# A change to a kernel

A Trainium2 kernel in raw Bass. Each change is traced through the code before it is run; then its result is given, and at the end why.

## The inputs

From the reference program:

~~~python
kernel_name = 'mk_seq_preln_d1_jaxref_r8_b07d44'
~~~

The reference program's inputs, by name, type and shape:

~~~text
L0_attn_hidden_states: float32 [1, 1024, 512]
L0_attn_w_q: float32 [512, 4096]
L0_attn_w_k: float32 [512, 1024]
L0_attn_w_v: float32 [512, 1024]
L0_attn_w_o: float32 [4096, 512]
L0_attn_w_lq: float32 [512, 128]
L0_attn_w_lk: float32 [128, 4096]
L0_attn_w_lv: float32 [512, 4096]
L0_attn_w_lo: float32 [4096, 512]
L0_ffn_W: float32 [512, 512]
L0_ffn_b: float32 [512]
L0_ffn_A: float32 [8, 16, 512]
L0_ffn_B: float32 [8, 512, 16]
L0_ffn_router_W: float32 [8, 512]
L0_ffn_router_b: float32 [8]
~~~

## The kernel

This version passes the check below. Parts that the changes do not touch are left out, as marked.

~~~python
from contextlib import ExitStack
import numpy as np
import concourse.bass as bass
from concourse import mybir
F32 = mybir.dt.float32
F32R = mybir.dt.float32r
ALU = mybir.AluOpType
ACT = mybir.ActivationFunctionType
AX = mybir.AxisListType
P = 128
S, D = 1024, 512
H, KVH, HD = 32, 8, 128
E, R, O = 8, 16, 512
GROUP = H // KVH
NT, ND = S // P, D // P
CH = 512
TPC = CH // P
HALF = HD // 2
THETA = 10000.0
SCALE = 1.0 / float(np.sqrt(HD))
EPS = 1e-5
LORA_SCALING = 32 / 16
Q_START, Q_STOP = 34 + 72 + 1, S - 1
MASKED = -3.0e38
RING = 3
WINDOWS = [(0, 0), (0, 1), (1, 0), (1, 1)]
NW = len(WINDOWS)
BLOCKS = [TPC * (c + 1) for _, c in WINDOWS]
BLOCK0 = [sum(BLOCKS[:w]) for w in range(NW)]
BPH = sum(BLOCKS)
TILE_SLOTS = [[0, 1, 1, 2], [1, 2, 4, 6], [0, 0, 1, 1], [3, 4, 5, 6]]
# ... lines 32 to 46 left out
ROPE = ("Q", "K", "LK")
def number_pieces():
    at, dve_at, n, m = {}, {}, 0, 0
    for hh in range(GROUP):
        for w in range(NW):
            for s, (name, _) in sorted(pieces_of(w, hh, True).items()):
                at[hh, w, s] = n
                n += 1
                if name not in ROPE:
                    dve_at[hh, w, s] = m
                    m += 1
    return at, n, dve_at, m
X_AT, XPG, FREE_AT, FREES_PER_GROUP = number_pieces()
X_BEFORE = 10
FREES_BEFORE = 6
ROPES_BEFORE = 4
ROPES_PER_GROUP = 2 * (2 * GROUP + 1)
VTS_PER_GROUP = 2 * (GROUP + 1)
LOADS_BEFORE = 6
LOADS_PER_GROUP = 5 * GROUP + 2
C_T, C_PV, C_OS, C_OL = 1, 3, 2, 1
def p_offset(c, t):
    return P * sum(TPC * c + k + 1 for k in range(t))
def block_columns(c, j):
    return P * max(0, j - TPC * c)
def attn_ffn_kernel(nc, x_in, w_q, w_k, w_v, w_o, w_lq, w_lk, w_lv, w_out_latent, W, b, A, B, router_W, router_b,
                    cos_in, sin_in, mask_in, ident_in, pick_in,
                    averaged_in, out, inverses):
    with ExitStack() as ctx:
        def sb(name, shape, dt=F32):
            return ctx.enter_context(nc.sbuf_tensor(name, shape, dt))
        def pair(name, shape):
            return sb(name + "_hi", shape, F32R), sb(name + "_lo", shape, F32R)
        def sem(name):
            return ctx.enter_context(nc.semaphore(name))
        cos = sb("cos", [P, S])
        sin = sb("sin", [P, S])
# ... lines 84 to 88 left out
        QT = pair("QT", [P, 2, S])
        KT = pair("KT", [P, S])
        LKT = pair("LKT", [P, S])
        V = pair("V", [P, NT, HD])
        LV = pair("LV", [P, NT, HD])
        vT = sb("vT", [P, S])
        probs = [sb(f"probs{c}", [P, p_offset(c, TPC)]) for c in range(2)]
        PT = pair("PT", [P, 2, CH])
        PTD = pair("PTD", [P, 2 * P])
        OT = pair("OT", [P, 2, S])
        o_raw = sb("o_raw", [P, 2, CH])
        inv_b = sb("inv_b", [P, 2, CH])
        rot_half = sb("rot_half", [P, 2, CH])
        rot = sb("rot", [P, RING, CH])
        Wq = pair("Wq", [P, ND, HD])
        Wk = pair("Wk", [P, ND, HD])
        Wv = pair("Wv", [P, ND, HD])
        Wlv = pair("Wlv", [P, ND, HD])
        Wlk = pair("Wlk", [P, HD])
        Wo = pair("Wo", [P, D])
        Wlo = pair("Wlo", [P, D])
# ... lines 110 to 116 left out
        scores = [ctx.enter_context(nc.psum_tensor(f"scores{i}", [P, 2, CH], F32)) for i in range(2)]
        bankT = [ctx.enter_context(nc.psum_tensor(f"bankT{i}", [P, CH], F32)) for i in range(2)]
        bankO = ctx.enter_context(nc.psum_tensor("bankO", [P, CH], F32))
        bankX = ctx.enter_context(nc.psum_tensor("bankX", [P, CH], F32))
        banksX = [bankX[:, :], scores[1][:, 1, :]]
        x_loaded, w_loaded = [sem("x_loaded0"), sem("x_loaded1")], [sem("w_loaded0"), sem("w_loaded1")]
        consts_loaded = sem("consts_loaded")
        ident_loaded, ffn_loaded, router_loaded = sem("ident_loaded"), sem("ffn_loaded"), sem("router_loaded")
        out_stored = sem("out_stored")
        scored, transposed, pv_done, x_ready = sem("scored"), sem("transposed"), sem("pv_done"), sem("x_ready")
        row_maxed, pt_lo, x_free, o_scaled, inverted = (sem("row_maxed"), sem("pt_lo"), sem("x_free"),
                                                        sem("o_scaled"), sem("inverted"))
        dve_step, act_step = sem("dve_step"), sem("act_step")
        exped, pt_hi, w_hi, rope_hi, o_hi, v_hi = (sem("exped"), sem("pt_hi"), sem("w_hi"), sem("rope_hi"),
                                                   sem("o_hi"), sem("v_hi"))
        inverses_stored, inverses_loaded = sem("inverses_stored"), sem("inverses_loaded")
        rope_raw, rope_half, rope_cos = sem("rope_raw"), sem("rope_half"), sem("rope_cos")
        rope_sum, rope_lo, o_lo, w_lo, cleared = (sem("rope_sum"), sem("rope_lo"), [sem("o_lo0"), sem("o_lo1")], sem("w_lo"),
                                                  sem("cleared"))
# ... lines 136 to 140 left out
        def block_no(g, hh, w, j):
            return (g * GROUP + hh) * BPH + BLOCK0[w] + j
        def unit_no(g, hh, w):
            return (g * GROUP + hh) * NW + w
        def n_out_low(g, hh, kind):
            return (g * GROUP + hh) * 2 + kind + 1 + C_OL
        def n_transposed(g, hh, w, j):
            return block_no(g, hh, w, j) + 1 + C_T
        def n_piece(g, hh, w, s):
            skipped = 8 if isinstance(g, int) and g == KVH - 1 and (hh, w) == (GROUP - 1, NW - 1) else 0
            return g * XPG + (X_BEFORE + X_AT[hh, w, s] + 1 - skipped)
        def n_free(g, hh, w, s):
            skipped = 4 if isinstance(g, int) and g == KVH - 1 and (hh, w) == (GROUP - 1, NW - 1) else 0
            return g * FREES_PER_GROUP + (FREES_BEFORE + FREE_AT[hh, w, s] + 1 - skipped)
        def piece_bank(hh, w, s, more):
            return sorted(pieces_of(w, hh, more)).index(s) % 2 if w in (1, 3) else 0
        def bank_x_taken(eng, g, hh, w, s, last):
            bank = piece_bank(hh, w, s, not (last and hh == GROUP - 1))
            ahead = [(h2, w2, s2, name) for h2, w2, more in windows(g, last) for s2, name in
                     sorted(pieces_of(w2, h2, more).items())
                     if (h2, w2, s2) < (hh, w, s) and piece_bank(h2, w2, s2, more) == bank]
            if bank and not (ahead and ahead[-1][:2] == (hh, w)):
                eng.wait_ge(row_maxed, tiles_made(g, hh, w))
                return
            if not ahead:
                eng.wait_ge(x_free, g * FREES_PER_GROUP + FREES_BEFORE)
                return
            h2, w2, s2, (name, n) = ahead[-1]
            if name in ROPE:
                eng.wait_ge(rope_raw, rope_no(g, h2, name, n) + 1)
            else:
                eng.wait_ge(x_free, n_free(g, h2, w2, s2))
        def rope_no(g, hh, name, n):
            base = g * ROPES_PER_GROUP + (ROPES_BEFORE + 4 * hh)
            return base + {"LK": 0, "K": 2, "Q": 4 if hh == GROUP - 1 else 2}[name] + n
        def vt_no(g, hh, name, n):
            return g * VTS_PER_GROUP + (2 + 2 * hh + {"LVT": 0, "VT": 2}[name] + n)
        def load_no(g, hh, name):
            order = (["Wk", "Wv"] if hh == GROUP - 1 else []) + ["Wq", "Wo", "Wlo", "Wlk", "Wlv"]
            return g * LOADS_PER_GROUP + (LOADS_BEFORE + 5 * hh + order.index(name))
        def n_latent_load(g, hh, name):
            before = g * LOADS_PER_GROUP + (LOADS_BEFORE + 5 * hh)
            return before - (1 if name == "Wlk" else 0)
        def tiles_made(g, hh, w):
            return TPC * (unit_no(g, hh, w) + 1)
        def last_block(g, hh, w):
            return block_no(g, hh, w, BLOCKS[w] - 1)
        def windows(g, last):
            for hh in range(GROUP):
                for w in range(NW):
                    yield hh, w, not (last and hh == GROUP - 1)
        def ring_slot(hh, w, j):
            ahead = sum(BLOCKS[k] - 1 for k in range(w)) + j
            return None if j == BLOCKS[w] - 1 else ahead % 2
        def pt_place(half, hh, w, j):
            slot = ring_slot(hh, w, j)
            if slot is None:
                return PTD[half][:, P:2 * P]
            return PT[half][:, slot, block_columns(WINDOWS[w][1], j):CH]
        def tile_view(ap, c):
            return ap if c == 0 else ap.rearrange("p (a n) -> p a n", a=2)
        def tile_bank(n, c, width):
            return scores[n % 2][:, 0, 0:width] if c == 0 else scores[n % 2][:, :, 0:width // 2]
        def prob_tile(c, t):
            width = P * (TPC * c + t + 1)
            return probs[c][:, p_offset(c, t):p_offset(c, t) + width]
        n_ffn_loads = 4 + ND
        W_raw = [(cos, sin)[k // 2][:, k % 2 * D:(k % 2 + 1) * D] for k in range(ND)]
        A_raw = vT[:, 0:D]
        B_raw = vT[:, D:2 * D].rearrange("p (k c) -> p k c", k=ND)
        rw_raw = rot[0:E, 0, :]
        WT = [h[:, :, :].rearrange("p a b -> p (a b)").rearrange("p (k n) -> p k n", k=ND) for h in QT]
        AT = [h[:, 0:CH].rearrange("p (k n) -> p k n", k=ND) for h in LKT]
        BT = [h[:, 0:O] for h in KT]
# ... lines 215 to 219 left out
        tT = lqT
        xsum = rot_half[:, 0, 0:ND]
        soft = rot_half[:, 0, 64:64 + 8 * E].rearrange("p (k e) -> p k e", e=E)
        four = [scores[k // 2][:, k % 2, :] for k in range(4)]
        N_JOBS = ND + 3
        block = ctx.enter_context(nc.Block())
        @block.sync
        def _(sp):
            def load_x(half):
                tiles = slice(half * TPC, (half + 1) * TPC)
                sp.dma_start(acc[:, tiles, :], x_in[0, half * CH:(half + 1) * CH, :].rearrange("(i p) d -> p i d", p=P))\
                    .then_inc(x_loaded[half], 16)
            def load(no, slot, src):
                if not (isinstance(no, int) and no < 2):
                    sp.wait_ge(w_lo, no - 1)
                width = CH if len(src.shape) == 3 or src.shape[1] == CH else HD
                place = stage[:, slot, 0:width]
                if len(src.shape) == 3:
                    place = place.rearrange("p (k n) -> p k n", k=ND)
                sp.dma_start(place, src).then_inc(w_loaded[slot], 16)
            def columns(w, at):
                return w[:, bass.ds(at, HD)].rearrange("(k p) n -> p k n", p=P)
# ... lines 242 to 250 left out
            def spread_inverses(g, hh, w):
                unit, c = unit_no(g, hh, w), WINDOWS[w][1]
                sp.wait_ge(inverted, unit + 1)
                sp.dma_start(inverses[w % 2].rearrange("(p t) -> p t", p=P), rinv[:, c, :]).then_inc(inverses_stored, 16)
                sp.wait_ge(inverses_stored, 16 * (unit + 1))
                sp.wait_ge(o_scaled, unit - 1 + C_OS)
                sp.dma_start(inv_b[:, w % 2, :], inverses[w % 2].rearrange("(a n) -> a n", a=1).broadcast_to([P, CH]))\
                    .then_inc(inverses_loaded, 16)
            def group_of_heads(g, last):
                for hh in range(GROUP):
# ... lines 261 to 263 left out
                    def fetch(name, src):
                        no = load_no(g, hh, name)
                        load(no, load_no(0, hh, name) % 2, src)
# ... lines 267 to 274 left out
                    if not more:
                        for k, src in enumerate((w_o[bass.ds(here, HD), :], w_out_latent[bass.ds(here, HD), :])):
                            load(load_no(g, hh, "Wk") + k, (load_no(0, hh, "Wk") + k) % 2, src)
                        spread_inverses(g, hh, 1)
                        sp.wait_ge(rope_lo, rope_no(g, hh, "LK", 1) + 1)
                        for k, table in enumerate((cos, sin)):
                            sp.dma_start(table[:, :].rearrange("p (k n) -> p k n", k=2),
                                         W[2 * k * P:2 * (k + 1) * P, :].rearrange("(k p) n -> p k n", p=P))\
                                .then_inc(ffn_loaded, 16)
                        sp.dma_start(rw_raw, router_W).then_inc(ffn_loaded, 16)
                        sp.wait_ge(x_ready, n_piece(g, hh, 1, 5))
                        sp.dma_start(A_raw, A.rearrange("e r d -> (e r) d")).then_inc(ffn_loaded, 16)
                        for k in range(ND):
# ... lines 288 to 315 left out
        def _(pe):
            def mm3(place, left, right, start, stop):
                pe.matmul(place, left[1], right[0], start=start, stop=False)
                pe.matmul(place, left[0], right[1], start=False, stop=False)
                return pe.matmul(place, left[0], right[0], start=False, stop=stop)
            def both(pair_, *index):
                return [h[index] for h in pair_]
            ALL = slice(None)
            def normalised_transpose(made, i):
                pe.wait_ge(xn_made, made + i + 1)
                if i >= 2:
                    pe.wait_ge(xt_lo, made + i - 1)
                for k in range(ND):
                    mm = pe.transpose(bankT[i % 2][:, k * P:(k + 1) * P],
                                      o_raw[:, i % 2, k * P:(k + 1) * P], ident[:, :])
                mm.then_inc(xt_ready, 1)
            def project(weights, n, bank=0, place=None):
                for k in range(ND):
                    mm = mm3(banksX[bank] if place is None else place, both(weights, ALL, k, ALL), both(xnT, ALL, k, slice(n * CH, n * CH + CH)),
                             k == 0, k == ND - 1)
                return mm
            def value_transposes(n, bank=0):
                for i in range(TPC):
                    mm = pe.transpose(banksX[bank][:, i * P:(i + 1) * P],
                                      vT[:, (n * TPC + i) * P:(n * TPC + i + 1) * P], ident[:, :])
                return mm
            def out_tile(c, i, bank=0):
                rows = slice((TPC * c + i) * P, (TPC * c + i + 1) * P)
                mm3(banksX[bank], both(OT, ALL, 0, rows), both(Wo, ALL, ALL), True, False)
                return mm3(banksX[bank], both(OT, ALL, 1, rows), both(Wlo, ALL, ALL), False, True)
# ... lines 346 to 360 left out
            def transpose_block(g, hh, w, j):
                c = WINDOWS[w][1]
                no = block_no(g, hh, w, j)
                if not (isinstance(no, int) and no < 2):
                    pe.wait_ge(pt_lo, no - 1)
                for t in range(max(0, j - TPC * c), TPC):
                    if j == 0:
                        pe.wait_ge(exped, tiles_made(g, hh, w) - TPC + t + 1)
                    at = p_offset(c, t) + j * P
                    mm = pe.transpose(bankT[j % 2][:, t * P:(t + 1) * P],
                                      probs[c][:, at:at + P], ident[:, :])
                mm.then_inc(transposed, 1)
            def pv_block(g, hh, w, j):
# ... lines 374 to 384 left out
                mm.then_inc(pv_done, 1)
            def piece(g, hh, w, s, name, n):
                bank_x_taken(pe, g, hh, w, s, g_last[0])
                bank = piece_bank(hh, w, s, not (g_last[0] and hh == GROUP - 1))
                if name == "LK":
                    pe.wait_ge(w_lo, n_latent_load(g, hh, "Wlk"))
                    mm = mm3(bankX[:, :], both(Wlk, ALL, ALL), both(lqT, ALL, slice(n * CH, n * CH + CH)), True, True)
                elif name == "LV":
                    pe.wait_ge(w_lo, n_latent_load(g, hh, "Wlv"))
                    mm = project(Wlv, n, bank)
                elif name in ("LVT", "VT"):
                    mm = value_transposes(n, bank)
                elif name == "Q":
                    pe.wait_ge(w_lo, load_no(g, hh, "Wq") + 1)
                    mm = project(Wq, n, bank)
                elif name == "K":
                    pe.wait_ge(w_lo, load_no(g, hh, "Wk") + 1)
                    mm = project(Wk, n, bank)
                elif name == "V":
                    pe.wait_ge(w_lo, load_no(g, hh, "Wv") + 1)
                    mm = project(Wv, n, bank)
                elif name == "OUT0":
                    pe.wait_ge(w_lo, out_weights(g, hh, g_last[0]))
                    pe.wait_ge(o_lo[0], n_out_low(g, hh, 1))
                    mm = out_tile(0, n, bank)
                else:
                    pe.wait_ge(o_lo[1], n_out_low(g, hh, 0) - 1)
                    mm = out_tile(1, n, bank)
                mm.then_inc(x_ready, 1)
            def ffn_transpose(n):
                if n == 0:
# ... lines 416 to 419 left out
                for m in range(ND):
                    if n < ND + 2:
                        src = (W_raw[m][:, n * P:(n + 1) * P] if n < ND else A_raw[:, m * P:(m + 1) * P] if n == ND
                               else B_raw[:, m, :])
                        mm = pe.transpose(four[n % 3][:, m * P:(m + 1) * P], src, ident[:, :])
                    else:
                        mm = pe.transpose(four[n % 3][:, m * E:(m + 1) * E], rw_raw[:, m * P:(m + 1) * P],
                                          ident[0:E, 0:E])
                mm.then_inc(f_ready, 1)
            g_last = [False]
            def out_weights(g, hh, last):
                if last and hh == GROUP - 1:
                    return load_no(g, hh, "Wk") + 2
                return load_no(g, hh, "Wlo") + 1
            def group_of_heads(g, last):
                g_last[0] = last
                for hh, w, more in windows(g, last):
                    nw, nhh = (w + 1) % NW, hh + (w == NW - 1)
                    def next_transposes(j):
                        if nhh < GROUP:
                            transpose_block(g, nhh, nw, j)
                        elif more:
                            transpose_block(g + 1, 0, 0, j)
                    for s in range(BLOCKS[w]):
                        if more or w < NW - 1:
                            for t in range(TPC):
# ... lines 446 to 448 left out
                                if t == 0 and w in (1, 2):
                                    pe.wait_ge(rope_lo, rope_no(g, hh, "LK", w - 1) + 1)
                                if t == 0 and w == 3:
                                    pe.wait_ge(rope_lo, rope_no(g, hh, "Q", 0) + 1)
                                if t == 0 and w == 0:
                                    pe.wait_ge(rope_lo, rope_no(g, hh, "LK", 0))
                                if t == 1 and w == 0:
                                    pe.wait_ge(x_free, g * FREES_PER_GROUP + FREES_BEFORE if hh == 0 else
                                               n_free(g, hh - 1, 3, 7))
                                if t == 1 and w == 2:
                                    pe.wait_ge(x_free, n_free(g, hh, 1, 7))
                                score_tile(no, t % 2, nhh, WINDOWS[nw][0], WINDOWS[nw][1], t)
                        if s in pieces_of(w, hh, more):
                            piece(g, hh, w, s, *pieces_of(w, hh, more)[s])
                        if w == NW - 1 and not more and s < N_JOBS:
                            ffn_transpose(s)
                        if s + 2 < BLOCKS[w]:
                            transpose_block(g, hh, w, s + 2)
                        if s == 0 and w in (0, 2):
                            if w == 2:
                                pe.wait_ge(x_free, n_free(g, hh, 1, 5))
                            elif hh == 0:
                                pe.wait_ge(x_free, g * FREES_PER_GROUP + FREES_BEFORE)
                        if s == BLOCKS[w] - 1:
                            next_transposes(0)
                        pv_block(g, hh, w, s)
                    next_transposes(1)
            pe.sem_inc(transposed, C_T)
            pe.sem_inc(pv_done, C_PV)
            pe.wait_ge(ident_loaded, 16)
            for i in range(TPC):
                normalised_transpose(0, i)
            places = (Wq, Wk, Wlv, Wv)
            for n in range(2):
                for x, weights in enumerate(places):
                    if n == 0:
                        pe.wait_ge(w_lo, x + 1)
                        pe.wait_ge(xt_lo, TPC)
                    elif x == 0:
                        pe.wait_ge(xt_lo, NT)
                    if n:
                        pe.wait_ge(*((rope_raw, x + 1) if x < 2 else (x_free, x - 1)))
                    project(weights, n, place=four[x]).then_inc(x_ready, 1)
                    if n == 0 and x < 2:
                        normalised_transpose(0, TPC + 2 * x)
                        normalised_transpose(0, TPC + 2 * x + 1)
            pe.wait_ge(rope_raw, 4)
            pe.wait_ge(rope_lo, 2)
            for t in range(TPC):
                if t == 1:
                    pe.wait_ge(x_free, 3)
                score_tile(t, t % 2, 0, 0, 0, t)
            for n in range(2):
                pe.wait_ge(x_free, 4)
                value_transposes(n, n).then_inc(x_ready, 1)
            transpose_block(0, 0, 0, 0)
            transpose_block(0, 0, 0, 1)
            with pe.Fori(0, KVH - 1) as g:
                group_of_heads(g, False)
            group_of_heads(KVH - 1, True)
            for n in range(TPC):
                pe.wait_ge(x_free, n_free(KVH - 1, GROUP - 1, 3, 7) + n - 1)
                if n == 0:
                    pe.wait_ge(o_lo[1], 2 * H + C_OL)
                out_tile(1, n, n % 2).then_inc(x_ready, 1)
            def tail_tile(i):
                if i == 0:
                    pe.wait_ge(pt_lo, H * BPH)
                    pe.wait_ge(router_loaded, 16 * 4)
                    pe.wait_ge(x_free, n_free(KVH - 1, GROUP - 1, 3, 7) + TPC)
                normalised_transpose(NT, i)
                for k in range(ND):
                    mm = pe.matmul(bankX[:, k:k + 1], o_raw[:, i % 2, k * P:(k + 1) * P], averaged[:, i:i + 1],
                                   start=(i + k == 0), stop=(i + k == NT + ND - 2))
                mm.then_inc(xt_used, 1)
            def y_bank(n):
                if n >= 4:
                    pe.wait_ge(y_added, n - 3)
                return four[n % 4]
            def base_tile(i):
                place = y_bank(i)
                if i == 0:
                    pe.wait_ge(f_lo, N_JOBS)
                pe.wait_ge(xt_lo, NT + i + 1)
                for k in range(ND):
                    mm = mm3(place, both(xnT, ALL, k, slice(i * P, (i + 1) * P)), both(WT, ALL, k, ALL), k == 0, k == ND - 1)
                mm.then_inc(y_ready, 1)
            def inner(n, place):
                for k in range(ND):
                    mm = mm3(place[:, :], both(AT, ALL, k, ALL), both(xnT, ALL, k, slice(n * CH, n * CH + CH)), k == 0,
                             k == ND - 1)
                mm.then_inc(f_ready, 1)
# ... lines 541 to 561 left out
        def _(act):
            def copy(place, src):
                return act.activation(place, src, ACT.Copy)
            def root(step, half):
                t = slice(half * TPC, (half + 1) * TPC)
                act.wait_ge(dve_step, 2 * step + 1)
                act.activation(std[:, 1, t], std[:, 0, t], ACT.Sqrt).then_inc(act_step, 1)
            def normalised_hi(made, tiles):
                for i in tiles:
                    act.wait_ge(xt_ready, made + i + 1)
                    copy(xnT[0][:, :, i * P:(i + 1) * P], bankT[i % 2][:, :].rearrange("p (k n) -> p k n", k=ND))\
                        .then_inc(xt_hi, 1)
            def weights_hi(no, slot, per_slot, places):
                act.wait_ge(w_loaded[slot], 16 * per_slot)
                place = places[0]
                src = stage[:, slot, 0:HD if places is Wlk else CH]
                if len(place.shape) == 3:
                    copy(place[:, :, :], src.rearrange("p (k n) -> p k n", k=ND)).then_inc(w_hi, 1)
                else:
                    copy(place[:, :], src).then_inc(w_hi, 1)
            def ffn_high(n):
                if n == 0:
                    act.wait_ge(scored, H * NW * TPC)
                act.wait_ge(f_ready, n + 1)
                src = four[n % 3]
                if n < ND:
                    copy(WT[0][:, n, :], src).then_inc(f_hi, 1)
                elif n == ND:
                    copy(AT[0], src.rearrange("p (k n) -> p k n", k=ND)).then_inc(f_hi, 1)
                else:
                    copy(BT[0], src).then_inc(f_hi, 1)
            def fetched(g, hh, name, places, at=None):
                no = load_no(0, hh, name) if at is None else at
                weights_hi(None, no % 2, g * (LOADS_PER_GROUP // 2) + (no // 2 + 1), places)
            def rope_take(n_x, no, slot, bank=0):
                if not (isinstance(no, int) and no < RING):
                    act.wait_ge(rope_lo, no - (RING - 1))
                act.wait_ge(x_ready, n_x)
                copy(rot[:, slot, :], banksX[bank] if isinstance(bank, int) else bank).then_inc(rope_raw, 1)
            def rope_high(no, slot, place):
                act.wait_ge(rope_sum, no + 1)
                copy(place, rot[:, slot, :]).then_inc(rope_hi, 1)
            def value_high(n_x, place, n, bank=0):
                act.wait_ge(x_ready, n_x)
                copy(place[:, n * TPC:(n + 1) * TPC, :], banksX[bank].rearrange("p (k n) -> p k n", k=TPC))\
                    .then_inc(v_hi, 1)
            def exp_tile(no, c, t):
                act.wait_ge(row_maxed, no + 1)
                act.activation(prob_tile(c, t), prob_tile(c, t), ACT.Exp, bias=nmax[:, c, t:t + 1], scale=-1.0,
                               accum_out=rsum[:, c, t:t + 1]).then_inc(exped, 1)
            def block_hi(g, hh, w, j):
                no = block_no(g, hh, w, j)
                c = WINDOWS[w][1]
                if not (isinstance(no, int) and no == 0):
                    ahead = 2 if (j < 2 or j == BLOCKS[w] - 1) else 1
                    act.wait_ge(pv_done, no - ahead + C_PV)
                else:
                    act.wait_ge(cleared, 1)
                act.wait_ge(transposed, n_transposed(g, hh, w, j))
                copy(pt_place(0, hh, w, j), bankT[j % 2][:, block_columns(c, j):CH]).then_inc(pt_hi, 1)
            highs = [{(0, 3): ("LK", 0), (1, 0): ("LK", 1), (3, 1): ("Q", 0), (3, 3): ("Q", 1)} for _ in range(GROUP)]
            highs[GROUP - 1].update({(2, 3): ("K", 0), (3, 0): ("K", 1)})
            def group_of_heads(g, last):
                for hh, w, more in windows(g, last):
# ... lines 626 to 628 left out
                    for s in range(BLOCKS[w]):
# ... lines 630 to 666 left out
                        if w == 1 and s == (4 if hh == GROUP - 1 else 1) and more:
                            act.wait_ge(x_ready, n_piece(g, hh, 0, 0))
                            fetched(g, hh, "Wq", Wq)
                        if w == 2 and s < 2:
                            if s == 0:
                                act.wait_ge(x_ready, n_piece(g, hh, 1, 7))
                            name, places = (("Wo", Wo), ("Wlo", Wlo))[s]
                            fetched(g, hh, name, places, load_no(0, hh, "Wk") + s if third else None)
# ... lines 675 to 677 left out
                    for j in range(2):
                        if nhh < GROUP:
                            block_hi(g, nhh, nw, j)
                        elif more:
                            block_hi(g + 1, 0, 0, j)
                    act.wait_ge(x_ready, n_piece(g, hh, *((0, 0) if c == 0 else (1, 7))))
                    act.wait_ge(o_scaled, unit_no(g, hh, w) + 1 + C_OS)
                    copy(OT[0][:, kind, c * CH:(c + 1) * CH], o_raw[:, w % 2, :]).then_inc(o_hi, 1)
# ... lines 686 to 691 left out
            def first_take(p):
                rope_take((1, 2, 5, 6)[p], p, p % RING, four[p % 2])
            def first_high(p):
                n = p // 2
                rope_high(p, p % RING, (QT[0][:, 0, n * CH:(n + 1) * CH], KT[0][:, n * CH:(n + 1) * CH])[p % 2])
            def first_latent(n):
                act.wait_ge(x_ready, 3 + 4 * n)
                copy(lqT[0][:, n * CH:(n + 1) * CH], four[2]).then_inc(v_hi, 1)
            normalised_hi(0, range(TPC, TPC + 2))
            weights_hi(3, 1, 2, Wv)
# ... lines 702 to 722 left out
            group_of_heads(KVH - 1, True)
            for half in range(2):
                root(2 + half, half)
                normalised_hi(NT, range(half * TPC, (half + 1) * TPC))
            act.wait_ge(f_free, 1)
            act.activation(soft[:, 2, :], soft[:, 0, :], ACT.Exp, bias=soft[:, 1, 0:1], scale=1.0,
# ... lines 729 to 733 left out
        def _(dve):
            def statistics(step, half):
                tiles = range(half * TPC, (half + 1) * TPC)
                for i in tiles:
                    dve.bn_stats(stats[:, i, :], acc[:, i, :]).then_inc(dve_chain, 1)
                chain[0] += TPC
                dve.wait_ge(dve_chain, chain[0])
                for i in tiles:
                    dve.bn_aggr(mv[:, i, :], stats[:, i, :]).then_inc(dve_chain, 1)
                chain[0] += TPC
                dve.wait_ge(dve_chain, chain[0])
                t = slice(tiles[0], tiles[-1] + 1)
                dve.tensor_scalar(std[:, 0, t], mv[:, t, 1], EPS, None, ALU.add).then_inc(dve_step, 1)
            def inverse_std(step, half):
                t = slice(half * TPC, (half + 1) * TPC)
                dve.wait_ge(act_step, step + 1)
                link(dve.reciprocal(std[:, 2, t], std[:, 1, t]))
                link(dve.tensor_tensor(std[:, 3, t], std[:, 2, t], std[:, 0, t], ALU.mult))
                link(dve.tensor_tensor(std[:, 2, t], std[:, 3, t], std[:, 1, t], ALU.add))
                link(dve.tensor_scalar(std[:, 3, t], std[:, 2, t], 0.5, None, ALU.mult))
                dve.reciprocal(std[:, 2, t], std[:, 3, t]).then_inc(dve_step, 1)
                dve.wait_ge(dve_step, 2 * step + 2)
            chain = [0]
            dve_chain = f_chain
            def link(ins):
                chain[0] += 1
                ins.then_inc(dve_chain, 1)
                dve.wait_ge(dve_chain, chain[0])
            def normalise(made, i):
                if i >= 2:
                    dve.wait_ge(xt_ready, made + i - 1)
                    if made:
                        dve.wait_ge(xt_used, i - 1)
                dve.tensor_scalar(o_raw[:, i % 2, :], acc[:, i, :], mv[:, i, 0:1], std[:, 2, i:i + 1],
                                  ALU.subtract, ALU.mult).then_inc(xn_made, 1)
            def normalised_lo(made, i):
                dve.wait_ge(xt_hi, made + i + 1)
                rows = slice(i * P, (i + 1) * P)
                dve.tensor_tensor(xnT[1][:, :, rows], bankT[i % 2][:, :].rearrange("p (k n) -> p k n", k=ND),
                                  f32(xnT[0][:, :, rows]), ALU.subtract).then_inc(xt_lo, 1)
            def row_max(no, parity, c, t):
                dve.wait_ge(scored, no + 1)
                dve.sem_inc(score_seen, 1)
                width = P * (TPC * c + t + 1)
                place = tile_view(prob_tile(c, t), c)
                src = scores[parity][:, 0, 0:width] if c == 0 else scores[parity][:, :, 0:width // 2]
                dve.tensor_tensor_reduce(place, src, tile_view(mask[:, S - width:S], c), -SCALE, -MASKED,
                                         ALU.add, ALU.min, nmax[:, c, t:t + 1]).then_inc(row_maxed, 1)
            def block_lo(g, hh, w, j):
                c = WINDOWS[w][1]
                dve.wait_ge(pt_hi, block_no(g, hh, w, j) + 1)
                dve.tensor_tensor(pt_place(1, hh, w, j), bankT[j % 2][:, block_columns(c, j):CH],
                                  f32(pt_place(0, hh, w, j)), ALU.subtract).then_inc(pt_lo, 1)
            def rotate(no, slot, n, place=None):
                half = n if place is None else place
                if not (isinstance(no, int) and no < 2):
                    dve.wait_ge(rope_sum, no - 1)
                dve.wait_ge(rope_raw, no + 1)
                t = slice(n * CH, (n + 1) * CH)
                dve.tensor_tensor(rot_half[0:HALF, half, :], rot[HALF:HD, slot, :], sin[HALF:HD, t], ALU.mult)
                dve.tensor_tensor(rot_half[HALF:HD, half, :], rot[0:HALF, slot, :], sin[0:HALF, t], ALU.mult)\
                    .then_inc(rope_half, 1)
            def value_copy(n_x, n, bank=0):
                dve.wait_ge(x_ready, n_x)
                dve.tensor_copy(vT[:, n * CH:(n + 1) * CH], banksX[bank]).then_inc(x_free, 1)
            def value_lo(n_v, places, n, bank=0):
                dve.wait_ge(v_hi, n_v)
                rows = slice(n * TPC, (n + 1) * TPC)
                dve.tensor_tensor(places[1][:, rows, :], banksX[bank].rearrange("p (k n) -> p k n", k=TPC),
                                  f32(places[0][:, rows, :]), ALU.subtract).then_inc(x_free, 1)
            def add_out(n_x, n_taken, i, bank=0):
                dve.wait_ge(x_ready, n_x)
                dve.wait_ge(x_free, n_taken - 1)
                dve.tensor_tensor(acc[:, i, :], banksX[bank], acc[:, i, :], ALU.add).then_inc(x_free, 1)
            def piece(g, hh, w, s, name, n, bank):
                n_x = n_piece(g, hh, w, s)
                if name in ROPE:
                    rotate(rope_no(g, hh, name, n), rope_no(0, hh, name, n) % RING, n)
                elif name in ("V", "LV"):
                    value_copy(n_x, n, bank)
                elif name in ("VT", "LVT"):
                    value_lo(vt_no(g, hh, name, n) + 3, V if name == "VT" else LV, n, bank)
                else:
                    add_out(n_x, n_free(g, hh, w, s), n + (TPC if name == "OUT1" else 0), bank)
            def ffn_low(n):
                src = four[n % 3]
                if n < ND + 2:
                    dve.wait_ge(f_hi, n + 1)
                    if n < ND:
                        hi, lo = f32(WT[0][:, n, :]), WT[1][:, n, :]
                    elif n == ND:
                        hi, lo = f32(AT[0]), AT[1]
                        src = src.rearrange("p (k n) -> p k n", k=ND)
                    else:
                        hi, lo = f32(BT[0]), BT[1]
                    dve.tensor_tensor(lo, src, hi, ALU.subtract).then_inc(f_lo, 1)
                else:
                    dve.wait_ge(f_ready, n + 1)
                    dve.tensor_copy(rwT, src[:, 0:ND * E].rearrange("p (k e) -> p k e", k=ND)).then_inc(f_lo, 1)
            def scale_out(g, hh, w):
                unit = unit_no(g, hh, w)
                kind, c = WINDOWS[w]
                dve.wait_ge(o_lo[c], n_out_low(g, hh, kind) - 1)
                dve.wait_ge(pv_done, last_block(g, hh, w) + 1 + C_PV)
                dve.wait_ge(inverses_loaded, 16 * (unit + 1))
                dve.tensor_tensor(o_raw[:, w % 2, :].rearrange("p (t q) -> p t q", q=P),
                                  bankO[:, :].rearrange("p (t q) -> p t q", q=P),
                                  inv_b[:, w % 2, :].rearrange("p (q t) -> p t q", q=P), ALU.mult).then_inc(o_scaled, 1)
            def out_low(g, hh, w):
                kind, c = WINDOWS[w]
                dve.wait_ge(o_hi, unit_no(g, hh, w) + 1)
                t = slice(c * CH, (c + 1) * CH)
                dve.tensor_tensor(OT[1][:, kind, t], o_raw[:, w % 2, :], f32(OT[0][:, kind, t]), ALU.subtract)\
                    .then_inc(o_lo[0], 1)
            def group_of_heads(g, last):
                for hh, w, more in windows(g, last):
                    nw, nhh = (w + 1) % NW, hh + (w == NW - 1)
                    c = WINDOWS[w][1]
                    for s in range(BLOCKS[w]):
                        if s == 0:
                            dve.wait_ge(exped, tiles_made(g, hh, w))
                            dve.reciprocal(rinv[:, c, :], rsum[:, c, :]).then_inc(inverted, 1)
                        if more or w < NW - 1:
                            for t in range(TPC):
                                if TILE_SLOTS[w][t] == s:
                                    if t == 0:
                                        dve.wait_ge(transposed, block_no(g, hh, w, 0) + C_T)
                                    row_max(tiles_made(g, hh, w) + t, t % 2, WINDOWS[nw][1], t)
                        here = pieces_of(w, hh, more)
                        if s in here and here[s][0] not in ("LK", "K"):
                            piece(g, hh, w, s, *here[s], piece_bank(hh, w, s, more))
                        if s + 2 < BLOCKS[w]:
                            block_lo(g, hh, w, s + 2)
                        if w == NW - 1 and not more and s < N_JOBS:
                            ffn_low(s)
                        if here.get(s - 1, ("", 0))[0] in ("LK", "K"):
                            piece(g, hh, w, s - 1, *here[s - 1], piece_bank(hh, w, s - 1, more))
                    for j in range(2):
                        if j == 1:
                            scale_out(g, hh, w)
                        if nhh < GROUP:
                            block_lo(g, nhh, nw, j)
                        elif more:
                            block_lo(g + 1, 0, 0, j)
                    if c == 0:
                        out_low(g, hh, w)
            dve.sem_inc(o_scaled, C_OS)
            dve.sem_inc(o_lo[0], C_OL)
            dve.wait_ge(x_loaded[0], 16)
            statistics(0, 0)
            inverse_std(0, 0)
            normalise(0, 0)
            normalise(0, 1)
            for i in range(TPC):
                normalised_lo(0, i)
                if i < 2:
                    normalise(0, i + 2)
            dve.wait_ge(x_loaded[1], 16)
            statistics(1, 1)
            inverse_std(1, 1)
            normalise(0, 4)
            normalise(0, 5)
            dve.wait_ge(consts_loaded, 48)
            dve.tensor_copy(mask[:, :], vT[:, :]).then_inc(mask_made, 1)
            def latent_lo(n):
                dve.wait_ge(v_hi, n + 1)
                dve.tensor_tensor(lqT[1][:, n * CH:(n + 1) * CH], four[2], f32(lqT[0][:, n * CH:(n + 1) * CH]),
                                  ALU.subtract).then_inc(x_free, 1)
            normalised_lo(0, 4)
            normalised_lo(0, 5)
            rotate(0, 0, 0, 0)
            normalise(0, 6)
            normalise(0, 7)
            normalised_lo(0, 6)
            normalised_lo(0, 7)
            rotate(1, 1, 0, 1)
            latent_lo(0)
            dve.wait_ge(mask_made, 1)
            value_copy(4, 0, 1)
            rotate(2, 2, 1, 0)
            rotate(3, 0, 1, 1)
            latent_lo(1)
            value_copy(8, 1, 1)
            for t in range(TPC):
                row_max(t, t % 2, 0, t)
            for n in range(2):
                value_lo(3 + n, V, n, n)
            block_lo(0, 0, 0, 0)
            block_lo(0, 0, 0, 1)
            with dve.Fori(0, KVH - 1) as g:
                group_of_heads(g, False)
            group_of_heads(KVH - 1, True)
            def last_add(n):
                add_out(n_piece(KVH - 1, GROUP - 1, 3, 7) + n + 1, n_free(KVH - 1, GROUP - 1, 3, 7) + n + 1, TPC + n, n % 2)
            def add_y(n):
                i = n % NT
                dve.wait_ge(y_ready, n + 1)
                dve.wait_ge(*((y_biased, i + 1) if n < NT else (y_added, i + 1)))
                dve.tensor_tensor(acc[:, i, :], four[n % 4], acc[:, i, :], ALU.add).then_inc(y_added, 1)
            dve.wait_ge(x_free, n_free(KVH - 1, GROUP - 1, 3, 7))
            statistics(2, 0)
            last_add(0)
            inverse_std(2, 0)
            normalise(NT, 0)
            normalise(NT, 1)
# ... lines 939 to 944 left out
            normalise(NT, 3)
            dve.wait_ge(x_free, n_free(KVH - 1, GROUP - 1, 3, 7) + TPC)
            statistics(3, 1)
            normalised_lo(NT, 2)
# ... lines 949 to 956 left out
            dve.wait_ge(xt_used, NT)
            dve.tensor_scalar(xsum, bankX[:, 0:ND], 1.0 / (Q_STOP - Q_START), None, ALU.mult).then_inc(f_lo, 1)
            add_y(TPC - 1)
            dve.wait_ge(f_ready, N_JOBS + 2)
            link(dve.tensor_tensor(soft[:, 0, :], bankT[0][:, 0:E], r_bias, ALU.add))
            link(dve.tensor_reduce(soft[:, 1, 2:3], soft[:, 0, :], AX.X, ALU.max))
            dve.tensor_scalar(soft[:, 1, 0:1], soft[:, 1, 2:3], -1.0, None, ALU.mult).then_inc(f_free, 1)
            dve.wait_ge(act_step, 5)
            link(dve.reciprocal(soft[:, 1, 3:4], soft[:, 1, 1:2]))
            link(dve.tensor_tensor(soft[:, 3, :], soft[:, 2, :], pick, ALU.mult))
            link(dve.tensor_reduce(soft[:, 4, 0:1], soft[:, 3, :], AX.X, ALU.add))
            link(dve.tensor_scalar(soft[:, 4, 1:2], soft[:, 4, 0:1], soft[:, 1, 3:4], LORA_SCALING, ALU.mult, ALU.mult))
            for n, src in enumerate((bankO, bankT[1])):
                dve.wait_ge(f_ready, N_JOBS + 1 + 2 * n)
                dve.tensor_scalar(o_raw[:, n, :], src[:, :], soft[:, 4, 1:2], None, ALU.mult).then_inc(f_free, 1)
            for n in range(2):
                dve.wait_ge(f_hi, ND + 3 + n)
                t = slice(n * CH, (n + 1) * CH)
                dve.tensor_tensor(tT[1][:, t], o_raw[:, n, :], f32(tT[0][:, t]), ALU.subtract).then_inc(f_lo, 1)
            for n in range(TPC, 2 * NT):
                add_y(n)
        @block.gpsimd
        def _(pool):
            def subtract(place, src, hi):
                return pool.tensor_tensor(place, src, f32(hi), ALU.subtract)
            def rope_add(no, slot, n, place=None):
                half = n if place is None else place
                pool.wait_ge(rope_half, no + 1)
                pool.tensor_tensor(rot[:, slot, :], rot[:, slot, :], cos[:, chunk(n)], ALU.mult).then_inc(rope_cos, 1)
                pool.wait_ge(rope_cos, no + 1)
                pool.tensor_tensor(rot[:, slot, :], rot[:, slot, :], rot_half[:, half, :], ALU.add).then_inc(rope_sum, 1)
            def rope_low(no, slot, places, at):
                pool.wait_ge(rope_hi, no + 1)
                subtract(places[1][at], rot[:, slot, :], places[0][at]).then_inc(rope_lo, 1)
            def weights_low(no, slot, places):
                pool.wait_ge(w_hi, no + 1)
                src = stage[:, slot, 0:HD if places is Wlk else CH]
                if len(places[0].shape) == 3:
                    subtract(places[1][:, :, :], src.rearrange("p (k n) -> p k n", k=ND), places[0][:, :, :])\
                        .then_inc(w_lo, 1)
                else:
                    subtract(places[1][:, :], src, places[0][:, :]).then_inc(w_lo, 1)
            def ropes(g, hh, name, places, at):
                for n in range(2):
                    rope_add(rope_no(g, hh, name, n), rope_no(0, hh, name, n) % RING, n)
                for n in range(2):
                    rope_low(rope_no(g, hh, name, n), rope_no(0, hh, name, n) % RING, places, at(n))
            ALL = slice(None)
            def chunk(n):
                return slice(n * CH, (n + 1) * CH)
            def out_low(g, hh, w):
                kind, c = WINDOWS[w]
                pool.wait_ge(o_hi, unit_no(g, hh, w) + 1)
                at = (ALL, kind, chunk(c))
                subtract(OT[1][at], o_raw[:, w % 2, :], OT[0][at]).then_inc(o_lo[1], 1)
            def group_of_heads(g, last):
                for hh, w, more in windows(g, last):
                    if w == 0:
                        ropes(g, hh, "LK", LKT, lambda n: (ALL, chunk(n)))
                        if more and hh == GROUP - 1:
                            for name, places in (("Wk", Wk), ("Wv", Wv)):
# ... lines 1018 to 1028 left out
                    if w == 2 and more:
                        k_no = [(rope_no(g, hh, "K", n), rope_no(0, hh, "K", n) % RING) for n in range(2)]
                        if hh == GROUP - 1:
                            rope_add(*k_no[0], 0)
                            rope_add(*k_no[1], 1)
                            rope_low(*k_no[0], KT, (ALL, chunk(0)))
                        rope_add(rope_no(g, hh, "Q", 0), rope_no(0, hh, "Q", 0) % RING, 0)
                        if hh == GROUP - 1:
                            rope_low(*k_no[1], KT, (ALL, chunk(1)))
                    if w == 3 and more:
                        rope_low(rope_no(g, hh, "Q", 0), rope_no(0, hh, "Q", 0) % RING, QT, q_at(0))
                        rope_add(rope_no(g, hh, "Q", 1), rope_no(0, hh, "Q", 1) % RING, 1)
                        rope_low(rope_no(g, hh, "Q", 1), rope_no(0, hh, "Q", 1) % RING, QT, q_at(1))
                        for name, places in (("Wlk", Wlk), ("Wlv", Wlv)):
                            weights_low(load_no(g, hh, name), load_no(0, hh, name) % 2, places)
                    if w == 3:
                        out_low(g, hh, w)
            pool.sem_inc(o_lo[1], C_OL)
            weights_low(0, 0, Wq)
            weights_low(1, 1, Wk)
            for tensor in (*PTD, *OT, *Wo, *Wlo):
                flat = tensor[tuple([ALL] * len(tensor.shape))]
                ins = pool.memset(f32(flat), 0.0)
            ins.then_inc(cleared, 1)
            weights_low(2, 0, Wlv)
# ... lines 1054 to 1062 left out
            group_of_heads(KVH - 1, True)
            pool.wait_ge(router_loaded, 16 * 4)
            for i in range(NT):
                pool.wait_ge(xn_made, NT + i + 1)
                pool.tensor_tensor(acc[:, i, :], acc[:, i, :], bias, ALU.add).then_inc(y_biased, 1)
_INS = ["L0_attn_hidden_states", "L0_attn_w_q", "L0_attn_w_k", "L0_attn_w_v", "L0_attn_w_o", "L0_attn_w_lq",
        "L0_attn_w_lk", "L0_attn_w_lv", "L0_attn_w_lo", "L0_ffn_W", "L0_ffn_b", "L0_ffn_A", "L0_ffn_B",
        "L0_ffn_router_W", "L0_ffn_router_b"]
def shape_constants():
    inv_freq = (1.0 / THETA ** (np.arange(0, HD, 2, dtype=np.float32) / HD)).astype(np.float32)
    freqs = np.outer(np.arange(S, dtype=np.float32), inv_freq).astype(np.float32)
    cos = np.tile(np.cos(freqs).T, (2, 1)).astype(np.float32)
    sin = np.concatenate([np.sin(freqs).T, -np.sin(freqs).T], 0).astype(np.float32)
    mask = np.zeros((P, S), np.float32)
    mask[:, S - P:] = np.where(np.tril(np.ones((P, P), bool)), 0.0, MASKED)
    pick = (np.arange(P)[:, None] // R == np.arange(E)[None, :]).astype(np.float32)
    token = np.arange(NT)[None, :] * P + np.arange(P)[:, None]
    averaged = ((token >= Q_START) & (token < Q_STOP)).astype(np.float32)
    return {"cos": cos, "sin": sin, "mask": mask, "ident": np.eye(P, dtype=np.float32), "pick": pick,
            "averaged": averaged}
def kernel(**inputs):
# ... lines 1084 to 1091 left out
    for name, a in arrays.items():
        args.append(nc.dram_tensor(name, a.shape, mybir.dt.from_np(a.dtype), kind="ExternalInput").ap())
    args.append(nc.dram_tensor("out", (1, S, D), F32, kind="ExternalOutput").ap())
    args.append(nc.dram_tensor("inverses", (2, CH), F32, kind="Internal").ap())
# ... lines 1096 to 1099 left out
~~~

## The check

Each version is built for the chip and then run in the instruction-level simulator with its race detector on. The run must end, and the outputs must be finite and agree with the reference within bounds. A version can fail by a data race, a semaphore race, a deadlock, NaN or inf, wrong values, a read of memory that it has not written, or a refusal by the build. The simulator fills memory that was never written with NaN and refuses most reads of bytes that still belong to an earlier tile. The race detector takes semaphore waits and drains, with what follows from them, as order. Queue order serves between TensorE's matmuls and transposes, except in the row-tile case below; on another engine it does not order a compute instruction's write after an earlier compute instruction's read, whatever the distance. It also counts as data races, when nothing orders them, two engines on one PSUM bank and 32-partition quadrant, reads included; two matmuls from different row tiles of one tiling mode into one bank and quadrant; and two Pool instructions in which different Q7 cores both read or both write the same 16 partitions, the cores being counted from each operand's start partition. A wait on an engine's compute instruction covers its earlier compute instructions. Most reads of SBUF or PSUM bytes last written under another tensor's name are refused, padding included.

## Change 1, to the kernel above

~~~diff
--- before.py
+++ after.py
@@ -168,6 +168,7 @@
             h2, w2, s2, (name, n) = ahead[-1]
             if name in ROPE:
                 eng.wait_ge(rope_raw, rope_no(g, h2, name, n) + 1)
+                eng.wait_ge(rope_half, rope_no(g, h2, name, n) + 1)
             else:
                 eng.wait_ge(x_free, n_free(g, h2, w2, s2))
         def rope_no(g, hh, name, n):
@@ -487,12 +488,17 @@
                     elif x == 0:
                         pe.wait_ge(xt_lo, NT)
                     if n:
-                        pe.wait_ge(*((rope_raw, x + 1) if x < 2 else (x_free, x - 1)))
+                        if x < 2:
+                            pe.wait_ge(rope_raw, x + 1)
+                            pe.wait_ge(rope_half, x + 1)
+                        else:
+                            pe.wait_ge(x_free, x - 1)
                     project(weights, n, place=four[x]).then_inc(x_ready, 1)
                     if n == 0 and x < 2:
                         normalised_transpose(0, TPC + 2 * x)
                         normalised_transpose(0, TPC + 2 * x + 1)
             pe.wait_ge(rope_raw, 4)
+            pe.wait_ge(rope_half, 4)
             pe.wait_ge(rope_lo, 2)
             for t in range(TPC):
                 if t == 1:
@@ -784,14 +790,14 @@
                 dve.wait_ge(pt_hi, block_no(g, hh, w, j) + 1)
                 dve.tensor_tensor(pt_place(1, hh, w, j), bankT[j % 2][:, block_columns(c, j):CH],
                                   f32(pt_place(0, hh, w, j)), ALU.subtract).then_inc(pt_lo, 1)
-            def rotate(no, slot, n, place=None):
+            def rotate(no, n_x, n, bank, place=None):
                 half = n if place is None else place
                 if not (isinstance(no, int) and no < 2):
                     dve.wait_ge(rope_sum, no - 1)
-                dve.wait_ge(rope_raw, no + 1)
+                dve.wait_ge(x_ready, n_x)
                 t = slice(n * CH, (n + 1) * CH)
-                dve.tensor_tensor(rot_half[0:HALF, half, :], rot[HALF:HD, slot, :], sin[HALF:HD, t], ALU.mult)
-                dve.tensor_tensor(rot_half[HALF:HD, half, :], rot[0:HALF, slot, :], sin[0:HALF, t], ALU.mult)\
+                dve.tensor_tensor(rot_half[0:HALF, half, :], bank[HALF:HD, :], sin[HALF:HD, t], ALU.mult)
+                dve.tensor_tensor(rot_half[HALF:HD, half, :], bank[0:HALF, :], sin[0:HALF, t], ALU.mult)\
                     .then_inc(rope_half, 1)
             def value_copy(n_x, n, bank=0):
                 dve.wait_ge(x_ready, n_x)
@@ -808,7 +814,7 @@
             def piece(g, hh, w, s, name, n, bank):
                 n_x = n_piece(g, hh, w, s)
                 if name in ROPE:
-                    rotate(rope_no(g, hh, name, n), rope_no(0, hh, name, n) % RING, n)
+                    rotate(rope_no(g, hh, name, n), n_x, n, banksX[bank])
                 elif name in ("V", "LV"):
                     value_copy(n_x, n, bank)
                 elif name in ("VT", "LVT"):
@@ -901,17 +907,17 @@
                                   ALU.subtract).then_inc(x_free, 1)
             normalised_lo(0, 4)
             normalised_lo(0, 5)
-            rotate(0, 0, 0, 0)
+            rotate(0, 1, 0, four[0], 0)
             normalise(0, 6)
             normalise(0, 7)
             normalised_lo(0, 6)
             normalised_lo(0, 7)
-            rotate(1, 1, 0, 1)
+            rotate(1, 2, 0, four[1], 1)
             latent_lo(0)
             dve.wait_ge(mask_made, 1)
             value_copy(4, 0, 1)
-            rotate(2, 2, 1, 0)
-            rotate(3, 0, 1, 1)
+            rotate(2, 5, 1, four[0], 0)
+            rotate(3, 6, 1, four[1], 1)
             latent_lo(1)
             value_copy(8, 1, 1)
             for t in range(TPC):
@@ -981,9 +987,10 @@
                 return pool.tensor_tensor(place, src, f32(hi), ALU.subtract)
             def rope_add(no, slot, n, place=None):
                 half = n if place is None else place
-                pool.wait_ge(rope_half, no + 1)
+                pool.wait_ge(rope_raw, no + 1)
                 pool.tensor_tensor(rot[:, slot, :], rot[:, slot, :], cos[:, chunk(n)], ALU.mult).then_inc(rope_cos, 1)
                 pool.wait_ge(rope_cos, no + 1)
+                pool.wait_ge(rope_half, no + 1)
                 pool.tensor_tensor(rot[:, slot, :], rot[:, slot, :], rot_half[:, half, :], ALU.add).then_inc(rope_sum, 1)
             def rope_low(no, slot, places, at):
                 pool.wait_ge(rope_hi, no + 1)
~~~

### Trace

1. The diff, hunk by hunk.
- Hunk 1, `bank_x_taken`: after a ROPE piece, PE also waits on `rope_half` before reusing the X bank (`bankX` or `scores[1][:, 1, :]`).
- Hunk 2, PE prologue: for `n == 1`, `x < 2`, a `rope_half >= x + 1` wait is added before `project` into `four[x]`, and `rope_half >= 4` before the first `score_tile`.
- Hunk 3, DVE `rotate`: new parameters `n_x` and `bank`. The wait `rope_raw >= no + 1` becomes `x_ready >= n_x`. Both multiplies read the PSUM `bank` in place of SBUF `rot[:, slot, :]`.
- Hunk 4, DVE `piece`: passes `n_x` and `banksX[bank]`.
- Hunk 5, DVE prologue: four `rotate` calls with `n_x` = 1, 2, 5, 6 and banks `four[0]`, `four[1]`, `four[0]`, `four[1]`.
- Hunk 6, Pool `rope_add`: the cos multiply waits on `rope_raw >= no + 1`, and the add waits on `rope_half >= no + 1`.

2. Are the new operands legal? `four[0]` is `scores[0][:, 0, :]` and `four[1]` is `scores[0][:, 1, :]`. Each is 512 fp32, which is 2 KiB, one bank. `bank[HALF:HD, :]` is partitions 64 to 127 with shape [64, 512], the same shape as `rot[HALF:HD, slot, :]` had. The Trainium skill, page "PSUM — Partial Sum Buffer", lets VectorE read PSUM and allows at most one tensor input from PSUM per instruction. Each multiply has one PSUM input, `bank`, and one SBUF input, `sin`. The PSUM input and `sin` start on the same partition (64, then 0). With only one SBUF tensor input, the two-SBUF-input hang condition does not apply. No allocation grows. The build has no printed reason to refuse.

3. Are the `x_ready` counts right? In the prologue PE increments `x_ready` once per `project`. For `n = 0` the order Wq, Wk, Wlv, Wv gives 1, 2, 3, 4, and for `n = 1` it gives 5, 6, 7, 8. The two `value_transposes` give 9 and 10, which matches `X_BEFORE = 10`. Q chunk 0 lands in `four[0]` at count 1, K chunk 0 in `four[1]` at 2, Q chunk 1 in `four[0]` at 5, and K chunk 1 in `four[1]` at 6. These equal the DVE arguments and ACT's `(1, 2, 5, 6)[p]` with `four[p % 2]`. PE writes those bytes under the name `scores0` before the read, and the increment sits on the last matmul of `project`. The read-after-write is ordered and the data is the right projection.

4. Can PE overwrite a bank while DVE still reads it? `rope_half` is incremented by the second multiply of each `rotate`, and a wait on it covers the first. `project(Wq, 1)` into `four[0]` waits `rope_half >= 1` (rotate 0). `project(Wk, 1)` into `four[1]` waits `rope_half >= 2` (rotate 1). The first `score_tile` follows `rope_half >= 4` (rotates 2 and 3). In the loop, `bank_x_taken` waits `rope_half >= rope_no + 1` when the previous piece on the bank is a ROPE piece. The two early returns of `bank_x_taken` depend on `pieces_of`, which is left out. The printed write-after-read paths are closed by the new waits.

5. Who else reads the bank at `x_ready >= 1`? ACT's `first_take(p)` calls `rope_take((1, 2, 5, 6)[p], p, p % RING, four[p % 2])`. For `p = 0`, `no = 0 < RING` skips the `rope_lo` wait. What remains is `act.wait_ge(x_ready, n_x)` with `n_x = 1`, then `copy(rot[:, slot, :], ...bank).then_inc(rope_raw, 1)`, which reads all 128 partitions of `four[0]`. DVE's `rotate(0, 1, 0, four[0], 0)` skips the `rope_sum` wait, waits `x_ready >= 1`, and reads partitions 64 to 127 and then 0 to 63 of the same bank. The line `dve.wait_ge(rope_raw, no + 1)`, which put DVE after the ACT copy, is removed. The same skill page states that ScalarE and VectorE on one bank and quadrant collide even when both only read, and the check counts this as a data race.

6. Does another wait order rotate 0 after take 0? Just before it, DVE runs `normalised_lo(0, 4)` and `normalised_lo(0, 5)`, which wait `xt_hi >= 5` and `xt_hi >= 6`. Those increments come from ACT's `normalised_hi(0, range(TPC, TPC + 2))`. The printed ACT code defines `first_take` and then issues `normalised_hi` for tiles 4 and 5 and `weights_hi(3, 1, 2, Wv)`. The calls to `first_take` are not printed before that line. They can only follow the definition, so they lie in the left-out lines 702 to 722. Take 0 therefore comes after the instruction that raises `xt_hi` to 6, and that wait does not cover it. DVE is not ordered after the ACT read.

7. Is ACT ordered after DVE instead? `rope_take` has no wait on `rope_half`. ACT's printed waits before take 0 are `xt_ready >= 6`, `w_loaded[1] >= 32` and `x_ready >= 1`.
- `xt_ready >= 6` derives from PE's `normalised_transpose(0, 5)`, which waited `xn_made >= 6` and `xt_lo >= 4`. Both are DVE instructions ahead of rotate 0.
- The load with `no = 3` waits `w_lo >= 2`, which is Pool's `weights_low(1, 1, Wk)` and has no link to DVE's rotate.

No printed line orders the two reads of `four[0]` in either direction, on any of the four quadrants.

8. Later rotates.
- Rotate 1 follows `normalised_lo(0, 7)`, which waits `xt_hi >= 8`. Whether take 1 precedes that ACT copy is in left-out lines.
- Rotate 2 waits `rope_sum >= 1` and `x_ready >= 5`. `rope_sum >= 1` covers take 0 through Pool, not take 2. Take 2 has `no = 2 < RING` and waits only `x_ready >= 5`.
- In the loop, the first LK piece has `rope_no = 4`. DVE waits `rope_sum >= 3` and ACT waits `rope_lo >= 2`, and both then wait on the same `n_piece`. Neither wait names the other engine's read of `banksX[bank]`.
- A middle trip (`g = 3`, `hh = 1`, LK 0) has `no = 54 + 8 = 62`, with waits `rope_sum >= 61` and `rope_lo >= 60`. The last group has the same form.

The unordered pair is built into the two functions, unless some other `pt_hi` wait happens to cover it.

9. Pool. The cos multiply rewrites `rot[:, slot, :]` in place after `rope_raw >= no + 1`. DVE no longer reads `rot` in `rotate`, so dropping `rope_half` there is safe. The add reads `rot_half[:, half, :]` after `rope_half >= no + 1`. DVE's rewrite of `rot_half` keeps `rope_sum >= no - 1`. Each semaphore that the changed waits use is incremented only by one engine's compute instructions, so no semaphore race is added.

10. Deadlock in the prologue? PE waits `rope_half >= 1` at `n = 1`, after tiles 4 to 7 are transposed. Rotate 0 needs `consts_loaded >= 48`, `xt_hi >= 6` and `x_ready >= 1`. Tiles 6 and 7 need `xn_made >= 7`, which DVE gives after rotate 0, and rotate 0 does not depend on them. `rope_half >= 4` needs rotate 3, which needs `x_ready >= 6` and `rope_sum >= 2`, both available earlier. The prologue has no cycle. A cycle in the loop depends on `pieces_of` and would come after the fault of step 7.

11. Weighing. The operands are legal, the counts match, and PE's reuse of the banks is guarded. The fault is the ACT copy in `rope_take` and the DVE multiplies in `rotate` reading one PSUM bank and its quadrants with only a shared wait on `x_ready`. It first arises at `four[0]` in the prologue and does not depend on the schedule, since the detector asks for an order. The forecast is a data race, reported as a PSUM bank conflict.

Verdict before the run: it fails with a data race (chance of passing: 3 in 100).

### Result

The version failed with a data race.

~~~text
PsumBankConflict: PSUM bank conflict (core 0): DVE READ(scores0) and the earlier Activation READ(scores0) both use PSUM bank 0, partitions 64-95, and nothing orders them: the earlier instruction is Activation instruction #13 and engine DVE is only synchronized with Activation instructions through #11.
Prior Instruction I-5377 : ACT Activation wait:S[x_ready]>=1 out=[dt.float32@rot_set:[[1536, 128], [1, 512]]] in=[dt.float32@scores0_set:[[1024, 128], [1, 512]], 0, 1, 0] func=ActivationFunctionType.Copy  update:S[rope_raw]++1
Current Instruction I-7368 : DVE TensorTensor wait:S[x_ready]>=1 out=[dt.float32@rot_half_set:[[1024, 64], [1, 512]]] in=[dt.float32@scores0_set+65536:[[1024, 64], [1, 512]], dt.float32@sin_set+65536:[[1024, 64], [1, 512]]] op=AluOpType.mult 
~~~

## Trying a fix

Step 5's fault: `rotate` reads `scores0`, bank 0, with Activation #13's copy uncovered (DVE synchronized through #11). `rotate` needs `rope_raw` back, for all calls. PE's added `rope_half` wait also needs deferred LK/K rotates before the next slot's piece and `block_lo`, or a cycle is likely.

~~~diff
--- before.py
+++ after.py
@@ -796,4 +796,5 @@
                     dve.wait_ge(rope_sum, no - 1)
                 dve.wait_ge(x_ready, n_x)
+                dve.wait_ge(rope_raw, no + 1)
                 t = slice(n * CH, (n + 1) * CH)
                 dve.tensor_tensor(rot_half[0:HALF, half, :], bank[HALF:HD, :], sin[HALF:HD, t], ALU.mult)
@@ -867,4 +868,6 @@
                                     row_max(tiles_made(g, hh, w) + t, t % 2, WINDOWS[nw][1], t)
                         here = pieces_of(w, hh, more)
+                        if here.get(s - 1, ("", 0))[0] in ("LK", "K"):
+                            piece(g, hh, w, s - 1, *here[s - 1], piece_bank(hh, w, s - 1, more))
                         if s in here and here[s][0] not in ("LK", "K"):
                             piece(g, hh, w, s, *here[s], piece_bank(hh, w, s, more))
@@ -873,6 +876,4 @@
                         if w == NW - 1 and not more and s < N_JOBS:
                             ffn_low(s)
-                        if here.get(s - 1, ("", 0))[0] in ("LK", "K"):
-                            piece(g, hh, w, s - 1, *here[s - 1], piece_bank(hh, w, s - 1, more))
                     for j in range(2):
                         if j == 1:
~~~

The `rope_raw` wait puts each DVE bank read after ACT's copy, and PE's `rope_half` waits still guard reuse. The moved rotate needs only score tiles that PE issues before its next piece, so `rope_half` arrives before PE's transpose of block s + 2. The remaining risk is a cycle through ACT's left-out take order or `pieces_of`; the rotate moves earlier only past work that itself likely follows the take. Chance of passing: 83 in 100.

The patched version passed the check.

The pass confirms that `rope_raw` in `rotate` orders both readers in all its calls. It cures the fault and gives up only the overlap of the multiplies with ACT's copy; `rotate` still reads the bank, and Pool's cos multiply still does not wait on `rope_half`. The chip was not tried. The moved hunk rests on the left-out `pieces_of` and ACT order, and no run tested it alone. "needs only score tiles" is false: that rotate also waits on `rope_raw` and `rope_sum`. The kept `x_ready` wait adds no order.

## Why change 1 failed

The deciding rule is in the message and in the Trainium skill, page "PSUM — Partial Sum Buffer": two engines may not use one bank and 32-partition quadrant unordered, even when both only read. Before the change `rotate` read SBUF `rot` after `rope_raw`, so only ACT read the bank. A chip would likely be harmed (not run): by that page, overlapping ScalarE and VectorE reads raise `PSUM_COLLISION` and mostly return wrong data.

The trace in hindsight. Step 5 decided it, and it holds. Steps 6 and 7 rested on the left-out ACT prologue for the place of `first_take(0)`; the message settles that doubt. The early returns of `bank_x_taken` in step 4 and a loop cycle in step 10 rested on the left-out `pieces_of`, and the failing run stopped before either. The patched version ran to the end with the LK and K rotates moved, so the runs do not tell whether the cycle existed without that move. The later pairs of step 8 were not reached; in the patched version the `rope_raw` wait in `rotate` orders each of them.

To carry over. When a read is moved from an SBUF copy to the PSUM bank it was copied from, list the other engines that use that bank and check that waits or drains, or what follows from them, order them on each quadrant that both use; a shared wait on the producer's semaphore orders neither reader against the other.
